# A change to a kernel

A Trainium2 kernel in raw Bass. Each change is traced through the code before it is run; then its result is given, and at the end why.

## The inputs

From the reference program:

~~~python
kernel_name = 'mk_flamingo_gated_d1_seqx_r2_c312c7'
~~~

The reference program's inputs, by name, type and shape:

~~~text
x: float32 [16, 224, 512]
ctx_1024: float32 [16, 750, 512]
g_xattn: float32 [1]
g_ffn: float32 [1]
L0_xattn_Wq: float32 [512, 512]
L0_xattn_Wk: float32 [512, 512]
L0_xattn_Wv: float32 [512, 512]
L0_xattn_Wo: float32 [512, 512]
L0_ffn_w1: float32 [8, 512, 2048]
L0_ffn_b1: float32 [8, 2048]
L0_ffn_w2: float32 [8, 2048, 512]
L0_ffn_b2: float32 [8, 512]
~~~

## The kernel

This version passes the check below. Parts that the changes do not touch are left out, as marked.

~~~python
from contextlib import ExitStack
import concourse.bass as bass
from concourse import mybir
F32 = mybir.dt.float32
F32R = mybir.dt.float32r
I32 = mybir.dt.int32
ALU = mybir.AluOpType
ACT = mybir.ActivationFunctionType
P = 128
HI, LO = 0, 1
TERMS = ((HI, HI), (HI, LO), (LO, HI))
RSQRT_SEED = float(0x5F3759DF)
EPS = 1e-5
def rsqrt_steps(nc, y, v, tmp, var):
    yield lambda: nc.vector.tensor_scalar(v, var, EPS, None, ALU.add)
    yield lambda: nc.vector.tensor_scalar(y.bitcast(I32), v.bitcast(I32), -0.5, RSQRT_SEED, ALU.mult, ALU.add)
    for _ in range(3):
        yield lambda: nc.vector.scalar_tensor_tensor(out=tmp, in0=y, scalar=-0.5, in1=y, op0=ALU.mult, op1=ALU.mult)
        yield lambda: nc.vector.tensor_tensor(tmp, tmp, v, ALU.mult)
        yield lambda: nc.vector.scalar_tensor_tensor(out=y, in0=tmp, scalar=1.5, in1=y, op0=ALU.add, op1=ALU.mult)
RSQRT_STEPS = 11
FOLD_STEPS = 6
MOMENT_STEPS = 3
def flamingo_block(nc, io, scr, out):
    B, L, D = io["x"].shape
    KT = D // P
    S = 3 * io["ctxT"].shape[3] // KT
    HEADS = 4
    HD = P // HEADS
    LT = L // 2
    SC = S // 3
    ST = S // 6
    STEPS = KT * 3
    SCALE = float(HD) ** -0.5
    E, C, _, _ = io["w1"].shape
    FC = 2 * P
    T = B * L // E
    NB = T // L
    COPIES = 3
    TB = 32
    LB = L // TB
    AHEAD = 6
    RING = 6
    VISIT = STEPS // 2
# ... lines 45 to 47 left out
    FILL = [(1, "K", 0), (1, "O", 0), (2, "K", 1), (2, "O", 1), (3, "K", 2), (3, "V", 2),
# ... lines 49 to 51 left out
    FILL_FIRST = [(0, "K", 6), (1, "T", 0), (1, "T", 1), (2, "Q", 0), (3, "Q", 1), (4, "K", 7), (5, "K", 8), (6, "K", 9),
# ... lines 53 to 55 left out
    FILL_LAST = [(0, "K", 0), (0, "K", 1), (1, "K", 2), (1, "O", 0), (2, "K", 3), (2, "V", 2), (3, "O", 1),
                 (3, "V", 3), (4, "V", 4), (5, "V", 5), (6, "K", 4), (7, "K", 5)]
    K_FIRST = {i: n + 1 for n, i in enumerate(i for _, k, i in FILL_FIRST if k == "K")}
    BANK = {(k, i): g % 3 for g, (_, k, i) in enumerate(FILL)}
    BANK_FIRST = {(k, i): g % 3 for g, (_, k, i) in enumerate(FILL_FIRST)}
    BANK_0 = {(k, i): g % 3 for g, (_, k, i) in enumerate(FILL_0)}
    BANK_BESIDE = {(k, i): g % 3 for g, (_, k, i) in enumerate(FILL_LAST)} | {("K", 4): 2, ("K", 5): 2}
    BANK_LAST = {("O", 0): 0, ("O", 1): 1}
    W_HI = {3: (4, 5), 5: (6, 7)}
    W_LO = {0: (2,), 1: (3,), 3: (4, 5), 5: (6, 7)}
    TURNS = {("T", 0): 24, ("Q", 0): 15}
    CTX_HI = {1: 2}
    CTX_LO = {1: 1, 2: 2}
    CTX_SPLITS = {5: 0, 6: 1, 7: 2}
    FOLD_AT = {-1: {7: (0,)}, 0: {6: (0,)}, B - 2: {3: (1,)}, B - 1: {4: (1,)}, B: {10: (1,)}}
    FOLD_USUAL = {3: (1,), 4: (0,)}
    HIDDEN_AT = {7: [(0, 0, 0)], 8: [(0, 0, 1)], 9: [(0, 1, 0)], 10: [(0, 1, 1)], 12: [(1, 0, 0), (1, 0, 1)]}
    def known(b, value):
        return isinstance(b, int) and b == value
    def fills(b):
        if known(b, -1):
            return FILL_FIRST
        if known(b, 0):
            return FILL_0
        if known(b, B - 1):
            return FILL_LAST
        if known(b, B):
            return [f for f in FILL if f[1] == "O"]
        return FILL
    def fills_at(b, s):
        return [(k, i) for t, k, i in fills(b) if t == s]
    def bank_of(b, kind, i):
        if known(b, 0):
            return BANK_0[kind, i]
        if known(b, B - 1):
            return BANK_BESIDE[kind, i]
        return (BANK_FIRST if known(b, -1) else BANK)[kind, i]
    def target(b, kind, i):
        return {"K": b + (i + AHEAD) // STEPS, "V": b + (i < 2), "Q": b + (i < KT), "T": b + 1}.get(kind, b - 1)
    def nth(kind, b, i):
        if kind == "K":
            return K_FIRST[i] if known(b, -1) else STEPS * b + AHEAD + i + 1
        return {"V": 6, "Q": KT, "T": 2, "O": 2}[kind] * target(b, kind, i) + tile_of(kind, i) + 1
    def tile_of(kind, i):
        return i % KT if kind == "Q" else i % 6 if kind == "V" else i
    def step_of(i):
        return (i + AHEAD) % STEPS
    def attends(b):
        return not isinstance(b, int) or 0 <= b < B
    def follows(b):
        return not isinstance(b, int) or b > 0
    def prepares(b, ahead=1):
        return not isinstance(b, int) or b + ahead < B
    def folds_at(b, s):
        return FOLD_AT.get(b, FOLD_USUAL).get(s, ())
    def whiches(b):
        return [w for s in range(STEPS) for w in folds_at(b, s)]
    def nth_fold(b, which):
        return sum(len(whiches(n)) for n in range(-1, b)) + whiches(b).index(which) + 1
    def own(eng):
        eng.nop(nofuse=True)
    def at(eng, sem_, value):
        if not isinstance(value, int) or value > 0:
            eng.wait_ge(sem_, value)
    def alone(eng, sem_, value):
        at(eng, sem_, value)
        own(eng)
    def batches(eng, body):
        body(-1, -1, 1)
        body(0, 0, 0)
        body(1, 0, 1)
        for h in range(1, (B - 2) // 2):
            body(2 * h, h, 0)
            body(2 * h + 1, h, 1)
        body(B - 2, (B - 2) // 2, 0)
        body(B - 1, (B - 2) // 2, 1)
        body(B, B // 2, 0)
    def experts(eng, body):
        body(0)
        body(1)
        with eng.Fori(2, E - 1) as e:
            body(e)
        body(E - 1)
    with ExitStack() as ctx:
        def sb(name, shape, dt=F32):
            return ctx.enter_context(nc.sbuf_tensor(name, shape, dt))
        def sem(name):
            return ctx.enter_context(nc.semaphore(name))
        scores_ps = ctx.enter_context(nc.psum_tensor("scores_ps", [P, HEADS, 512], F32))
        heads_ps = ctx.enter_context(nc.psum_tensor("heads_ps", [P, 512], F32))
        fill_ps = ctx.enter_context(nc.psum_tensor("fill_ps", [P, 3, 512], F32))
        w = {k: sb(f"w{k}", [P, 2, KT, D], F32R) for k in "KQVO"}
        ctx_raw = sb("ctx_raw", [P, 2, KT * SC])
        ctx_hl = sb("ctx_hl", [P, 3, 2, KT, SC], F32R)
        k_stage = sb("k_stage", [P, 3, 2, SC], F32R)
# ... lines 151 to 155 left out
        x_raw = sb("x_raw", [P, 2 * D])
        x_mr = sb("x_mr", [P, 2, L])
        x_res = sb("x_res", [P, KT, L])
        x1T = x_res[:]
        x_t = x_raw[:, 0:KT * L].rearrange("p (t l) -> p t l", t=KT)
# ... lines 161 to 179 left out
        HALF = (KT // 2) * D
# ... lines 181 to 184 left out
        SLOT = HEADS * 2 * L
        assert T <= D and KT * FC == 2 * D == HALF and HALF <= 3 * 2 * SC and 2 * T == 4 * L
        def v_place(par, i):
            return 6 + i if i < 2 and par else i
        def halves_in(slot):
            return min(2 * len(w), -(-SLOT * (slot + 1) // HALF))
        def raw_of(e, m, c):
            if known(e, 0) and m == 1 and c < 2:
                return x_raw[:, 0:HALF] if c == 0 else ctx_raw[:].rearrange("p r s -> p (r s)")[:, 0:HALF]
            if m == 1:
                return v_flat[:, c % 2 * HALF:(c % 2 + 1) * HALF]
            return v_flat[:, 2 * HALF:3 * HALF] if c % 2 == 0 else probs_flat[:, 2 * SLOT:2 * SLOT + HALF]
        def w_tile(e, m, c):
            return raw_of(e, m, c).rearrange("p (t f) -> p t f", t=KT if m == 1 else 2)
        w1 = w["V"][:].rearrange("p a t d -> p (a t d)").rearrange("p (s a t f) -> p s a t f", s=2, a=2, t=KT)
        w2 = w["K"][:].rearrange("p a t d -> p (a t d)").rearrange("p (s a t d) -> p s a t d", s=2, a=2, t=2)
        xt = w["Q"][:].rearrange("p a t d -> p (a t d)")[:, 0:2 * KT * T].rearrange("p (a t l) -> p a t l", a=2, t=KT)
        xt_raw = [ctx_raw[:, r, 0:2 * T].rearrange("p (t l) -> p t l", t=2) for r in range(2)]
        hid = q_stage[:].rearrange("p r h l -> p (r h l)").rearrange("p (k l) -> p k l", k=2).bitcast(F32)
        hid_hl = ctx_hl[:].rearrange("p c a t s -> p (c a t s)")[:, 0:8 * T].rearrange("p (s a k l) -> p s a k l", s=2, a=2, k=2)
        norm = xnT[:].rearrange("p a t l -> p (a t l)")[:, 0:2 * T].rearrange("p (a l) -> p a l", a=2).bitcast(F32)
        q_flat = q_stage[:].rearrange("p r h l -> p (r h) l").bitcast(F32)
        def fold_in(b):
            return x_t if known(b, B) else x1T if b < 1 else q_flat
        outT = probs_flat[:, 0:KT * T].rearrange("p (t l) -> p t l", t=KT)
        resT = probs_flat[:, SLOT:SLOT + KT * T].rearrange("p (t l) -> p t l", t=KT)
        y_ps = scores_ps
        hid_ps = [fill_ps[:, 0, :], fill_ps[:, 1, :], fill_ps[:, 2, :], heads_ps[:]]
        def fill_bank(b, kind, i):
            return scores_ps[:, BANK_LAST[kind, i], :] if known(b, B) else fill_ps[:, bank_of(b, kind, i), :]
        def ctx_chunk(c, a):
            return ctx_hl[:, c, a].rearrange("p t s -> p (t s)")
# ... lines 217 to 225 left out
        s_sq, s_fold, s_part_st, s_gath_in = sem("squares"), sem("fold_step"), sem("part_stored"), sem("gath_in")
# ... lines 227 to 235 left out
        s_k_st = [sem(f"k_stored{r}") for r in range(RING)]
# ... lines 237 to 243 left out
        s_ew_lo = {m: sem(f"w{m}_lo") for m in (1, 2)}
        s_xt_in, s_xt_hi, s_xt_lo = sem("xt_in"), sem("xt_hi"), sem("xt_lo")
        s_b1_in, s_b2_in, s_res_in = sem("b1_in"), sem("b2_in"), sem("res_in")
        s_hid_full, s_gelu, s_h_hi, s_h_lo = sem("hid_full"), sem("gelu_ready"), sem("hid_hi"), sem("hid_lo")
# ... lines 248 to 250 left out
        def chunk_place(par, c):
            return (3 * par + c) % 2
        def chunk_round(h, par, c):
            return 3 * h + (3 * par + c) // 2
        @block.sync
        def _(sp):
            def load_ctx(n, h, par, c):
                alone(sp, s_ctx_lo, 3 * n + c - 1)
                place = chunk_place(par, c)
                sp.dma_start(ctx_raw[:, place], io["ctxT"][bass.ds(n, 1), c].rearrange("a p s -> p (a s)")
                             ).then_inc(s_ctx_in[place], 16)
            def gather_k(n, j):
                r = j % 3
                alone(sp, s_k_st[j % RING], 16 * (2 * n + j // RING + 1))
                alone(sp, s_scores, STEPS * n + j - 2)
                for t, half in enumerate((HI, LO, HI)):
                    sp.dma_start(k_st3[t * HD:(t + 1) * HD, r].bitcast(F32),
                                 scr["k"][j % RING, half].rearrange("(j p) s -> p j s", p=HD)).then_inc(s_k_in[r], 16)
            def gather_q(n, mt):
                r = mt % 2
                alone(sp, s_q_st[mt], 16 * (n + 1))
                alone(sp, s_scores, STEPS * n + 3 * (mt - 2) + 3)
                for t, half in enumerate((HI, HI, LO)):
                    sp.dma_start(q_st3[t * HD:(t + 1) * HD, r].bitcast(F32),
                                 scr["q"][mt, half].rearrange("(j p) l -> p j l", p=HD)).then_inc(s_q_in[r], 16)
            def load_w(n):
                sp.dma_start(w_raw[n], io[f"W{'KQVO'[n // 2]}T"][n % 2]).then_inc(s_w_in[n], 16)
            def body(b, h, par):
                nh, npar = (h, 1) if par == 0 else (h + 1, 0)
                for s in range(STEPS):
# ... lines 281 to 286 left out
                    if prepares(b) and s == 10:
                        gather_q(b + 1, 0)
                    if known(b, B - 1) and s == 0:
                        expert_start()
                    if known(b, B - 1) and s == 5:
                        load_w1(0, 1)
                    if attends(b) and prepares(b) and s in (1, 2, 6):
                        load_ctx(b + 1, nh, npar, {1: 0, 2: 1, 6: 2}[s])
                    if s == {-1: 4, 0: 5}.get(b, 2) and prepares(b, 2):
                        load_xT(b + 2)
                    if known(b, 0) and s == 0:
                        load_sums(-1)
                    if s == (8 if known(b, 0) else 7) and attends(b):
# ... lines 300 to 306 left out
            def load_xT(n):
                if n == 1:
                    alone(sp, full["T"], 2)
                alone(sp, s_x_lo, n - 1)
                sp.dma_start(x_t, io["xT"][bass.ds(n, 1)].rearrange("a p t l -> p (a t) l")).then_inc(s_xT_in, 16)
            def load_mr(n):
                alone(sp, s_x_norm, n - 1)
                alone(sp, s_stat_st, 16 * n)
                for m in range(2):
                    sp.dma_start(x_mr[:, m, :], scr["stat"][n, m * L:(m + 1) * L].partition_broadcast(P)).then_inc(s_mr_in, 16)
            def load_residual(b):
                alone(sp, s_x1T_st, 16 * b)
                alone(sp, s_fold, FOLD_STEPS * nth_fold(b, 1 if b > 0 else 0))
                sp.dma_start(x_res[:], io["xT"][b]).then_inc(s_xr_in, 16)
            def load_sums(b):
                alone(sp, s_part_st, 16 * (b + 2))
                alone(sp, s_tot, b + 1)
                sp.dma_start(gath[:], scr["part"].rearrange("(g i) c -> i g c", i=TB)).then_inc(s_gath_in, 16)
            def load_xt(e):
                if known(e, 0):
                    alone(sp, s_ctx_lo, 3 * B)
                    alone(sp, s_x1T_st, 16 * NB)
                alone(sp, s_xt_lo, 2 * e)
                if known(e, 1):
                    alone(sp, s_x1T_st, 16 * B)
                for half in range(2):
                    for i in range(NB):
                        sp.dma_start(xt_raw[half][:, :, i * L:(i + 1) * L],
                                     scr["x1T"][bass.ds(e * NB + i, 1), :, half * KT // 2:(half + 1) * KT // 2, :]
                                     .rearrange("b p t l -> p (b t) l")).then_inc(s_xt_in, 16)
            def load_norm(e):
                if known(e, 0):
# ... lines 339 to 350 left out
            def load_w1(e, c):
                alone(sp, s_ew_lo[1], C * e + c - 1)
                if known(e, 0) and c == 0:
                    alone(sp, s_x_lo, B - 1)
                if known(e, 0) and c == 1:
                    alone(sp, s_xt_lo, 2)
                if known(e, 0) and c > 1:
                    alone(sp, s_av, STEPS * B)
                sp.dma_start(raw_of(e, 1, c), io["w1"][bass.ds(e, 1), c].rearrange("a p f -> p (a f)")
                             ).then_inc(s_ew_in[1, c % 2], 16)
            def load_w2(e, c):
                alone(sp, s_ew_lo[2], C * e + c - 1)
                if known(e, 0):
                    alone(sp, s_av, STEPS * B)
                sp.dma_start(raw_of(e, 2, c), io["w2"][bass.ds(e, 1), c].rearrange("a p d -> p (a d)")
                             ).then_inc(s_ew_in[2, c % 2], 16)
            def load_b1(e):
                alone(sp, s_gelu, 2 * C * e)
                sp.dma_start(b1[:], io["b1"][bass.ds(e, 1)].rearrange("a p f -> p (a f)")).then_inc(s_b1_in, 16)
            def expert_start():
                load_xt(0)
                load_norm(0)
                load_w1(0, 0)
                load_b1(0)
            def expert(e):
                for c in range(C):
                    if known(e, 0) and c == 0:
                        load_w1(0, 2)
                    if not (known(e, 0) and c < 3):
                        load_w1(e, c)
                    if c == 0 and not known(e, 0):
                        load_b1(e)
                    load_w2(e, c)
                    if known(e, 0) and c == 4:
                        load_sums(B)
                    if c == 2:
                        alone(sp, s_gb2, e)
                        sp.dma_start(b2[:], io["b2"][bass.ds(e, 1)].rearrange("a p f -> p (a f)")).then_inc(s_b2_in, 16)
                    if c == 3 and not known(e, E - 1):
                        load_xt(e + 1)
                        load_norm(e + 1)
                    if c == 5:
                        if known(e, 0):
                            alone(sp, s_x1T_st, 16 * B)
                            alone(sp, s_av, STEPS * B)
                        alone(sp, s_out, KT * e)
                        for i in range(NB):
                            sp.dma_start(resT[:, :, i * L:(i + 1) * L],
                                         scr["x1T"][bass.ds(e * NB + i, 1)].rearrange("b p t l -> p (b t) l")
                                         ).then_inc(s_res_in, 16)
# ... lines 401 to 421 left out
        def _(pool):
# ... lines 423 to 428 left out
            def store_q(b, i):
                n, mt = target(b, "Q", i), i % KT
                alone(pool, done["Q"], nth("Q", b, i))
                at(pool, s_q_in[mt % 2], 16 * COPIES * (2 * n + mt // 2 - 1))
                own(pool)
                pool.dma_start(scr["q"][mt].rearrange("h p l -> p h l"), q_stage[:, mt % 2].bitcast(F32)
                               ).then_inc(s_q_st[mt], 16)
            def store_k(b, i):
                n, j = target(b, "K", i), step_of(i)
                alone(pool, done["K"], nth("K", b, i))
                at(pool, s_k_in[(j - RING) % 3], 16 * COPIES * (4 * n + (j - RING) // 3 + 1))
                own(pool)
                pool.dma_start(scr["k"][j % RING].rearrange("h p s -> p h s"), k_stage[:, j % 3].bitcast(F32)
                               ).then_inc(s_k_st[j % RING], 16)
            def body(b, h, par):
                if known(b, 0):
                    store_stats(-1)
                for s in range(STEPS):
                    for kind, i in fills_at(b, s):
# ... lines 448 to 451 left out
                        if (kind, i) == ("O", 1):
                            alone(pool, s_x1, 2 * b)
                            pool.dma_start(scr["x1T"][b - 1], x1T).then_inc(s_x1T_st, 16)
                    if whiches(b) and s == max(FOLD_AT.get(b, FOLD_USUAL)):
                        store_sums(b)
                    if s == (9 if known(b, 0) else 8) and attends(b):
                        store_stats(b)
            def store_sums(b):
                alone(pool, s_fold, FOLD_STEPS * nth_fold(b, whiches(b)[-1]))
                if b > -1:
                    alone(pool, s_gath_in, 16 * (b + 1))
                pool.dma_start(scr["part"], part[:].rearrange("p w h k -> p (w h k)")).then_inc(s_part_st, 16)
            def store_stats(b):
                alone(pool, s_stat, b + 2)
                pool.dma_start(scr["stat"][b + 2].rearrange("(c i) -> c i", i=TB), st_row[:]).then_inc(s_stat_st, 16)
# ... lines 467 to 474 left out
            for r in range(RING):
                pool.wait_ge(s_k_st[r], 16 * 2 * B)
            for mt in range(KT):
                pool.wait_ge(s_q_st[mt], 16 * B)
            pool.wait_ge(s_stored, 16 * (E - 1))
        @block.tensor
        def _(pe):
            def three_terms(out_, lhsT, rhs, halves=None):
                for kt in range(KT):
                    if halves is not None and kt % (KT // 2) == 0:
                        pe.wait_ge(s_w_lo, halves + 2 * kt // KT + 1)
                    for t, (a, c) in enumerate(TERMS):
                        last = pe.matmul(out_, lhsT(kt, a), rhs(kt, c), start=(kt == 0 and t == 0),
                                         stop=(kt == KT - 1 and t == 2))
                return last
# ... lines 490 to 504 left out
            def scores(b, s):
                mt = s // 3
                slot, r = mt % 2, s % 3
                if s % 3 == 0:
                    pe.wait_ge(s_q_in[slot], 16 * COPIES * (2 * b + mt // 2 + 1))
                pe.wait_ge(s_k_in[r], 16 * COPIES * (4 * b + s // 3 + 1))
                at(pe, s_probs, STEPS * b + s)
                for t in range(2):
                    for j in range(HEADS):
                        last = pe.matmul(scores_ps[0:ST, j, t * L:(t + 1) * L], k_st3[:, r, j, t * ST:(t + 1) * ST],
                                         q_st3[:, slot, j, :], start=True, stop=True)
                last.then_inc(s_scores, 1)
            def heads(b, par, h):
                if h == 0:
                    pe.wait_ge(done["V"], 6 * (b + 1))
                at(pe, s_o_lo, 2 * b + h)
                for mt in (2 * h, 2 * h + 1):
                    cols = slice(mt % 2 * L, (mt % 2 + 1) * L)
                    for pair in range(3):
                        step = 3 * mt + pair
                        pe.wait_ge(s_probs, STEPS * b + step + 1)
                        for t in range(2):
                            for j in range(HEADS):
                                last = pe.matmul(heads_ps[j * HD:(j + 1) * HD, cols],
                                                 v_sb[0:ST, v_place(par, 2 * pair + t), mt * P + j * HD:mt * P + (j + 1) * HD],
                                                 probs[0:ST, step % VISIT, j, t * L:(t + 1) * L],
                                                 start=(pair == 0 and t == 0), stop=(pair == 2 and t == 1))
                        last.then_inc(s_av, 1)
            def fill(b, kind, i):
                bank_free(b, kind, i)
# ... lines 535 to 569 left out
                else:
# ... lines 571 to 574 left out
                    for half in range(2):
                        dt = 2 * i + half
                        last = three_terms(ps[:, half * L:(half + 1) * L],
                                           lambda kt, a: w["O"][:, a, kt, dt * P:(dt + 1) * P], lambda kt, a: oT[:, a, kt, :])
                last.then_inc(full[kind], 1)
            def body(b, h, par):
                for s in range(STEPS):
# ... lines 582 to 590 left out
                        fill(b, kind, i)
                    if known(b, B - 1) or known(b, B) and s == 0:
                        for c, k, half in HIDDEN_AT.get(s + STEPS * (b - B + 1), ()):
                            hidden(0, c, k, (half,))
                    if known(b, B) and s == 3:
                        hidden(0, 1, 1)
                        hidden(0, 2, 0)
                        hidden(0, 2, 1)
            def turns(n):
                for _ in range(n):
                    pe.transpose(heads_ps[:, 0:P], ident[:], ident[:])
            def hidden(e, c, k, halves=(0, 1)):
                slot = c % 2
                if 0 not in halves:
                    hidden_half(e, c, k, 1)
                    return
                if k == 0:
                    pe.wait_ge(s_ew_lo[1], C * e + c + 1)
                    if c == 0:
                        pe.wait_ge(s_xt_lo, 2 * (e + 1))
                bank = 2 * (c % 2) + k
                if known(e, 0) and bank == 3 and c == 1:
                    pe.wait_ge(s_o_lo, 2 * B)
                elif known(e, 0) and c < 2:
                    kind, i = [(kind, i) for _, kind, i in fills(B - 1) if bank_of(B - 1, kind, i) == bank][-1]
                    pe.wait_ge(done[kind], nth(kind, B - 1, i))
                at(pe, s_gelu, 2 * (C * e + c - 2) + k + 1)
                for half in halves:
                    hidden_half(e, c, k, half)
            def hidden_half(e, c, k, half):
                slot, bank = c % 2, 2 * (c % 2) + k
                for kt in range(half * KT // 2, (half + 1) * KT // 2):
                    for t, (a, d) in enumerate(TERMS):
                        last = pe.matmul(hid_ps[bank][:, 0:T], w1[:, slot, a, kt, k * P:(k + 1) * P], xt[:, d, kt, :],
                                         start=(kt == 0 and t == 0), stop=(kt == KT - 1 and t == 2))
                if half == 1:
                    last.then_inc(s_hid_full, 1)
            def y(e, c):
                slot = c % 2
                pe.wait_ge(s_ew_lo[2], C * e + c + 1)
                pe.wait_ge(s_h_lo, C * e + c + 1)
                if c == 0:
                    at(pe, s_out, KT * e)
                    if known(e, 0):
                        pe.wait_ge(s_x1, 2 * B)
                for dt in range(KT):
                    for k in range(2):
                        for t, (a, d) in enumerate(TERMS):
                            last = pe.matmul(y_ps[:, dt, 0:T], w2[:, slot, a, k, dt * P:(dt + 1) * P],
                                             hid_hl[:, slot, d, k, :], start=(c == 0 and k == 0 and t == 0),
                                             stop=(c == C - 1 and k == 1 and t == 2))
                    last.then_inc(s_y, 1)
            def expert(e):
                for c in range(C + 1):
                    for k in range(2):
                        if c < C and not (known(e, 0) and c < 3):
                            hidden(e, c, k)
                    if c > 0:
                        y(e, c - 1)
# ... lines 650 to 654 left out
        def _(act):
            def ctx_hi(n, h, par, c):
                act.wait_ge(s_ctx_in[chunk_place(par, c)], 16 * (chunk_round(h, par, c) + 1))
                at(act, full["K"], STEPS * (n - 1) + 9 + c + 1)
                at(act, full["V"], 6 * (n - 1) + 2 * (c + 1))
                nc.scalar.copy(ctx_chunk(c, HI), ctx_raw[:, chunk_place(par, c)]).then_inc(s_ctx_hi, 1)
            def w_hi(n):
                act.wait_ge(s_w_in[n], 16)
                nc.scalar.copy(w["KQVO"[n // 2]][:, HI, (n % 2) * KT // 2:(n % 2 + 1) * KT // 2, :],
                               w_raw_3d[n]).then_inc(s_w_hi, 1)
            def sigmoid(b, s):
                act.wait_ge(s_scores, STEPS * b + s + 1)
                at(act, s_av, STEPS * b + s - VISIT + 1)
                if known(b, 0) and s < VISIT:
                    act.wait_ge(s_w_lo, halves_in(s))
                nc.scalar.activation(probs[0:ST, s % VISIT], scores_ps[0:ST, :, 0:2 * L], ACT.Sigmoid,
                                     scale=SCALE).then_inc(s_probs, 1)
            def o_hi(b, h):
                act.wait_ge(s_av, STEPS * b + VISIT * (h + 1))
                if h == 0:
                    at(act, full["O"], 2 * b)
                nc.scalar.copy(oT[:, HI, 2 * h:2 * h + 2, :], heads_ps[:, 0:2 * L].rearrange("p (t l) -> p t l", l=L)
                               ).then_inc(s_o_hi, 1)
            def leave(b, kind, i):
# ... lines 679 to 686 left out
                elif kind == "K":
                    j = step_of(i)
                    at(act, s_k_st[(j - 3) % RING], 16 * (2 * n + (j - 3) // RING + 1))
                    nc.scalar.copy(k_stage[:, j % 3, HI, :], ps[:, 0:SC]).then_inc(hi["K"], 1)
                elif kind == "Q":
                    mt = i % KT
                    at(act, s_q_st[(mt - 2) % KT], 16 * (n + mt // 2))
                    if i == 0 and b > 0 and whiches(b):
                        act.wait_ge(s_fold, FOLD_STEPS * nth_fold(b, whiches(b)[-1]))
                    nc.scalar.copy(q_stage[:, i % 2, HI, :], ps[:, 0:L]).then_inc(hi["Q"], 1)
                else:
                    raise AssertionError("values leave by leave_v")
            def square(b, which):
                k = nth_fold(b, which)
                if which == 0:
                    act.wait_ge(s_xT_in, 16 * (b + 2))
                else:
                    act.wait_ge(s_x1, 2 * b)
                if known(b, B):
                    act.wait_ge(s_ew_lo[1], 1)
                elif b > 0:
                    for mt in range(KT):
                        act.wait_ge(s_q_st[mt], 16 * (b + 1))
                at(act, s_fold, FOLD_STEPS * (k - 1))
                nc.scalar.activation(fold_in(b), x_t if which == 0 else x1T, ACT.Square).then_inc(s_sq, 1)
            def leave_v(b, par, i):
                act.wait_ge(full["V"], nth("V", b, i))
                at(act, s_av, STEPS * b)
                nc.scalar.copy(v_sb[0:ST, v_place(1 - par if i < 2 else par, i % 6), :], fill_bank(b, "V", i)[0:ST, :]).then_inc(done["V"], 1)
            def body(b, h, par):
                nh, npar = (h, 1) if par == 0 else (h + 1, 0)
                for s in range(STEPS):
# ... lines 719 to 732 left out
                    if s == (4 if known(b, 0) else 1) and attends(b) and prepares(b):
                        act.wait_ge(s_x_norm, b + 1)
                        act.wait_ge(full["Q"], KT * (b + 1))
                        nc.scalar.copy(xnT[:, HI], x_t).then_inc(s_x_hi, 1)
                    if known(b, -1):
                        for which in folds_at(b, s):
# ... lines 739 to 744 left out
                            act.wait_ge(s_g_in, 32)
                            nc.scalar.activation(gate[:], g_in[:], ACT.Tanh).then_inc(s_gate, 1)
                    elif s in CTX_SPLITS and attends(b) and prepares(b):
                        ctx_hi(b + 1, nh, npar, CTX_SPLITS[s])
                    if known(b, B - 1):
                        if s == 3:
                            xt_hi(0)
                        if s == 5:
                            e_hi(0, 1, 0)
                        if s == 7:
                            e_hi(0, 1, 1)
                        if s == 11:
                            gelu(0, 0)
                    if known(b, B) and s == 2:
                        e_hi(0, 1, 2)
                        e_hi(0, 2, 0)
                    if known(b, B) and s == 10:
                        e_hi(0, 2, 1)
                        gelu(0, 1)
                        square(B, 1)
            def xt_hi(e):
                at(act, s_hid_full, 2 * C * e)
                if known(e, 0):
                    act.wait_ge(full["Q"], 4 * B)
                for half in range(2):
                    act.wait_ge(s_normed, 2 * e + half + 1)
                    nc.scalar.copy(xt[:, HI, 2 * half:2 * half + 2, :], xt_raw[half]).then_inc(s_xt_hi, 1)
            def e_hi(e, m, c):
                slot = c % 2
                act.wait_ge(s_ew_in[m, slot], 16 * (C // 2 * e + c // 2 + 1))
                if known(e, 0) and c == 0:
                    act.wait_ge(full["V"] if m == 1 else full["K"], (6 if m == 1 else 12) * B)
                if m == 1:
                    at(act, s_hid_full, 2 * (C * e + c - 1))
                    nc.scalar.copy(w1[:, slot, HI], w_tile(e, 1, c)).then_inc(s_ew_hi[1], 1)
                else:
                    at(act, s_y, KT * (C * e + c - 1))
                    nc.scalar.copy(w2[:, slot, HI], w_tile(e, 2, c)).then_inc(s_ew_hi[2], 1)
            def gelu(e, c):
                if c == 0:
                    act.wait_ge(s_b1_in, 16 * (e + 1))
                    if known(e, 0):
                        for mt in range(KT):
                            act.wait_ge(s_q_st[mt], 16 * B)
                at(act, s_h_lo, C * e + c)
                for k in range(2):
                    act.wait_ge(s_hid_full, 2 * (C * e + c) + k + 1)
                    nc.scalar.activation(hid[:, k, :], hid_ps[2 * (c % 2) + k][:, 0:T], ACT.Gelu_apprx_tanh,
                                         bias=b1[:, 2 * c + k:2 * c + k + 1]).then_inc(s_gelu, 1)
            def expert(e):
                first = known(e, 0)
                if not first:
                    xt_hi(e)
                    e_hi(e, 1, 0)
                for c in range(2 if first else 0, C):
                    if c + 1 < C:
                        e_hi(e, 1, c + 1)
                    e_hi(e, 2, c)
                    gelu(e, c)
# ... lines 804 to 810 left out
        def _(dve):
            def ctx_lo(n, par, c):
                dve.wait_ge(s_ctx_hi, 3 * n + c + 1)
                nc.vector.tensor_tensor(ctx_chunk(c, LO), ctx_raw[:, chunk_place(par, c)], ctx_chunk(c, HI).bitcast(F32),
                                        ALU.subtract).then_inc(s_ctx_lo, 1)
            def w_lo(n):
                dve.wait_ge(s_w_hi, n + 1)
                part = w["KQVO"[n // 2]][:, :, (n % 2) * KT // 2:(n % 2 + 1) * KT // 2, :]
                nc.vector.tensor_tensor(part[:, LO], w_raw_3d[n], part[:, HI].bitcast(F32),
                                        ALU.subtract).then_inc(s_w_lo, 1)
            def rsqrt(done_, k, var, y, tmp):
                for i, step in enumerate(rsqrt_steps(nc, var, y, tmp, var)):
                    step().then_inc(done_, 1)
                    dve.wait_ge(done_, k + i + 1)
            def ln_first():
# ... lines 826 to 834 left out
                for t in range(2):
                    last = nc.vector.tensor_scalar(x_rows[:, t, :], x_rows[:, t, :], mv[:, 0, t:t + 1],
                                                   mv[:, 1, t:t + 1], ALU.subtract, ALU.mult)
                last.then_inc(s_xn, 1)
            def fold(b, which):
                k = FOLD_STEPS * (nth_fold(b, which) - 1)
                src = x_t if which == 0 else x1T
                t = fold_in(b)
                pair = t.rearrange("p (w h) l -> p w h l", h=2)
                if known(b, -1):
                    dve.wait_ge(s_clear, 2)
                dve.wait_ge(s_sq, nth_fold(b, which))
                nc.vector.tensor_tensor(t[:, 0:2], t[:, 0:2], t[:, 2:4], ALU.add).then_inc(s_fold, 1)
                dve.wait_ge(s_fold, k + 1)
                nc.vector.tensor_tensor(t[:, 2:4], src[:, 0:2], src[:, 2:4], ALU.add).then_inc(s_fold, 1)
                dve.wait_ge(s_fold, k + 2)
                nc.vector.tensor_tensor(pair[:, :, 0], pair[:, :, 0], pair[:, :, 1], ALU.add).then_inc(s_fold, 1)
                dve.wait_ge(s_fold, k + 3)
                for h in range(2):
                    nc.vector.transpose(pair[:, h, 1], pair[:, h, 0]).then_inc(s_fold, 1)
                if b > -1:
                    dve.wait_ge(s_part_st, 16 * (b + 1))
                dve.wait_ge(s_fold, k + 5)
                nc.vector.tensor_reduce(part[:, which], pair[:, :, 1].rearrange("p w (k i) -> p w k i", i=TB),
                                        axis=mybir.AxisListType.X, op=ALU.add).then_inc(s_fold, 1)
            def moments(b):
                k = b + 1
# ... lines 862 to 883 left out
            def x_norm(n):
                dve.wait_ge(s_xT_in, 16 * n)
                dve.wait_ge(s_mr_in, 32 * n)
                bc = [x_mr[:, m, :].unsqueeze(1).broadcast_to([P, KT, L]) for m in range(2)]
                nc.vector.tensor_tensor(x_t, x_t, bc[0], ALU.subtract).then_inc(s_x_cent, 1)
                dve.wait_ge(s_x_cent, n)
                nc.vector.tensor_tensor(x_t, x_t, bc[1], ALU.mult).then_inc(s_x_norm, 1)
            def x_lo(n):
                dve.wait_ge(s_x_hi, n)
                nc.vector.tensor_tensor(xnT[:, LO], x_t, xnT[:, HI].bitcast(F32), ALU.subtract).then_inc(s_x_lo, 1)
            def o_lo(b, h):
                dve.wait_ge(s_o_hi, 2 * b + h + 1)
                nc.vector.tensor_tensor(oT[:, LO, 2 * h:2 * h + 2, :], heads_ps[:, 0:2 * L].rearrange("p (t l) -> p t l", l=L),
                                        oT[:, HI, 2 * h:2 * h + 2, :].bitcast(F32), ALU.subtract).then_inc(s_o_lo, 1)
# ... lines 898 to 923 left out
            def body(b, h, par):
                nh, npar = (h, 1) if par == 0 else (h + 1, 0)
                for s in range(STEPS):
# ... lines 927 to 948 left out
                    if s == (9 if known(b, 0) else 8) and attends(b):
                        moments(b)
                    if known(b, B - 1):
                        if s == 2:
                            normalise(0)
                        if s == 3:
                            xt_lo(0)
                        if s == 5:
                            e_lo(0, 1, 0)
                        if s == 7:
                            e_lo(0, 1, 1)
                    if known(b, B) and s == 2:
                        split_hidden(0, 0)
                        e_lo(0, 1, 2)
                        e_lo(0, 2, 0)
                    if known(b, B) and s == 10:
                        e_lo(0, 2, 1)
                        split_hidden(0, 1)
                        fold(B, 1)
            def xt_lo(e):
                for half in range(2):
                    dve.wait_ge(s_xt_hi, 2 * e + half + 1)
                    nc.vector.tensor_tensor(xt[:, LO, 2 * half:2 * half + 2, :], xt_raw[half],
                                            xt[:, HI, 2 * half:2 * half + 2, :].bitcast(F32), ALU.subtract
                                            ).then_inc(s_xt_lo, 1)
            def e_lo(e, m, c):
                slot = c % 2
                wm = w1 if m == 1 else w2
                dve.wait_ge(s_ew_hi[m], C * e + c + 1)
                nc.vector.tensor_tensor(wm[:, slot, LO], w_tile(e, m, c), wm[:, slot, HI].bitcast(F32), ALU.subtract
                                        ).then_inc(s_ew_lo[m], 1)
            def split_hidden(e, c):
                slot = c % 2
                dve.wait_ge(s_gelu, 2 * (C * e + c + 1))
                at(dve, s_y, KT * (C * e + c - 1))
                if known(e, 0) and c == 0:
                    dve.wait_ge(full["K"], 12 * B)
                    dve.wait_ge(full["V"], 6 * B)
                nc.vector.tensor_copy(hid_hl[:, slot, HI], hid).then_inc(s_h_hi, 1)
                dve.wait_ge(s_h_hi, C * e + c + 1)
                nc.vector.tensor_tensor(hid_hl[:, slot, LO], hid, hid_hl[:, slot, HI].bitcast(F32), ALU.subtract
                                        ).then_inc(s_h_lo, 1)
            def normalise(e):
                dve.wait_ge(s_xt_in, 16 * 2 * NB * (e + 1))
                dve.wait_ge(s_norm_in, 32 * NB * (e + 1))
                bc = [norm[:, m, :].unsqueeze(1).broadcast_to([P, KT // 2, T]) for m in range(2)]
                for half in range(2):
                    nc.vector.tensor_tensor(xt_raw[half], xt_raw[half], bc[0], ALU.subtract).then_inc(s_centred, 1)
                for half in range(2):
                    dve.wait_ge(s_centred, 2 * e + half + 1)
                    nc.vector.tensor_tensor(xt_raw[half], xt_raw[half], bc[1], ALU.mult).then_inc(s_normed, 1)
            def add_bias(e):
                dve.wait_ge(s_b2_in, 16 * (e + 1))
                nc.vector.tensor_scalar(gb2[:], b2[:], gate[:, 1:2], None, ALU.mult).then_inc(s_gb2, 1)
                dve.wait_ge(s_gb2, e + 1)
                dve.wait_ge(s_res_in, 16 * NB * (e + 1))
                for dt in range(KT):
                    nc.vector.tensor_scalar(resT[:, dt, :], resT[:, dt, :], gb2[:, dt:dt + 1], None, ALU.add
                                            ).then_inc(s_res, 1)
            def leave_y(e):
                at(dve, s_stored, 16 * e)
                if known(e, 0):
                    dve.wait_ge(s_av, STEPS * B)
                for dt in range(KT):
                    dve.wait_ge(s_y, KT * (C * (e + 1) - 1) + dt + 1)
                    dve.wait_ge(s_res, KT * e + dt + 1)
                    nc.vector.scalar_tensor_tensor(out=outT[:, dt, :], in0=y_ps[:, dt, 0:T], scalar=gate[:, 1:2],
                                                   in1=resT[:, dt, :], op0=ALU.mult, op1=ALU.add).then_inc(s_out, 1)
            def expert(e):
                first = known(e, 0)
                if not first:
                    xt_lo(e)
                    e_lo(e, 1, 0)
                    leave_y(e - 1)
                for c in range(2 if first else 0, C):
                    if c + 1 < C:
                        e_lo(e, 1, c + 1)
                    e_lo(e, 2, c)
                    split_hidden(e, c)
                    if first and c == 5:
                        moments(B)
                    if c == 5 and not known(e, E - 1):
                        normalise(e + 1)
                    if c == 6:
                        add_bias(e)
# ... lines 1034 to 1040 left out
def build(nc, io, out):
    B, L, D = io["x"].shape
    S = 3 * io["ctxT"].shape[3] * 128 // D
    scr = {
        "k": nc.dram_tensor("k_scr", (6, 2, 128, S // 3), F32).ap(),
        "q": nc.dram_tensor("q_scr", (4, 2, 128, L), F32).ap(),
        "x1T": nc.dram_tensor("x1T_scr", (B, 128, D // 128, L), F32).ap(),
        "part": nc.dram_tensor("part_scr", (128, 4 * (L // 32)), F32).ap(),
        "stat": nc.dram_tensor("stat_scr", (B + 3, 32 * 32), F32).ap(),
    }
    flamingo_block(nc, io, scr, out)
def kernel(x, ctx_1024, g_xattn, g_ffn, L0_xattn_Wq, L0_xattn_Wk, L0_xattn_Wv, L0_xattn_Wo, L0_ffn_w1, L0_ffn_b1,
# ... lines 1053 to 1057 left out
    E, F = L0_ffn_b1.shape
    D = L0_ffn_b2.shape[1]
    B, S, _ = ctx_1024.shape
    def halves(wt):
        return np.asarray(wt).T.reshape(2, 2, 128, D).transpose(0, 2, 1, 3).reshape(2, 128, 2 * D)
    laid = {
# ... lines 1064 to 1079 left out
    for name, a in laid.items():
        a = np.ascontiguousarray(np.asarray(a))
        arrays[f"{name}_in"] = a
        io[name] = nc.dram_tensor(f"{name}_in", a.shape, mb.dt.from_np(a.dtype), kind="ExternalInput").ap()
    out = nc.dram_tensor("out", (E, 128, D // 128, x.shape[0] * x.shape[1] // E), mb.dt.from_np(np.asarray(x).dtype), kind="ExternalOutput").ap()
# ... lines 1085 to 1089 left out
~~~

## The check

Each version is built for the chip and then run in the instruction-level simulator with its race detector on. The run must end, and the outputs must be finite and agree with the reference within bounds. A version can fail by a data race, a semaphore race, a deadlock, NaN or inf, wrong values, a read of memory that it has not written, or a refusal by the build. The simulator fills memory that was never written with NaN and refuses most reads of bytes that still belong to an earlier tile.

## Change 1, to the kernel above

~~~diff
--- before.py
+++ after.py
@@ -69,7 +69,8 @@
     CTX_SPLITS = {5: 0, 6: 1, 7: 2}
     FOLD_AT = {-1: {7: (0,)}, 0: {6: (0,)}, B - 2: {3: (1,)}, B - 1: {4: (1,)}, B: {10: (1,)}}
     FOLD_USUAL = {3: (1,), 4: (0,)}
-    HIDDEN_AT = {7: [(0, 0, 0)], 8: [(0, 0, 1)], 9: [(0, 1, 0)], 10: [(0, 1, 1)], 12: [(1, 0, 0), (1, 0, 1)]}
+    HIDDEN_AT = {7: [(0, 0, 0)], 8: [(0, 0, 1), (0, 1, 0)], 9: [(0, 1, 1), (1, 0, 0)], 10: [(1, 0, 1)],
+                 12: [(2, 0, 0), (2, 0, 1)]}
     def known(b, value):
         return isinstance(b, int) and b == value
     def fills(b):
@@ -189,8 +190,10 @@
         def halves_in(slot):
             return min(2 * len(w), -(-SLOT * (slot + 1) // HALF))
         def raw_of(e, m, c):
-            if known(e, 0) and m == 1 and c < 2:
-                return x_raw[:, 0:HALF] if c == 0 else ctx_raw[:].rearrange("p r s -> p (r s)")[:, 0:HALF]
+            if known(e, 0) and m == 1 and c < 3:
+                return ctx_raw[:].rearrange("p r s -> p (r s)")[:, 0:HALF] if c == 1 else x_raw[:, 0:HALF]
+            if known(e, 0) and m == 2 and c == 0:
+                return k_stage[:].rearrange("p r h s -> p (r h s)")[:, 0:HALF].bitcast(F32)
             if m == 1:
                 return v_flat[:, c % 2 * HALF:(c % 2 + 1) * HALF]
             return v_flat[:, 2 * HALF:3 * HALF] if c % 2 == 0 else probs_flat[:, 2 * SLOT:2 * SLOT + HALF]
@@ -205,7 +208,9 @@
         norm = xnT[:].rearrange("p a t l -> p (a t l)")[:, 0:2 * T].rearrange("p (a l) -> p a l", a=2).bitcast(F32)
         q_flat = q_stage[:].rearrange("p r h l -> p (r h) l").bitcast(F32)
         def fold_in(b):
-            return x_t if known(b, B) else x1T if b < 1 else q_flat
+            if known(b, B):
+                return ctx_raw[:, 0, 0:KT * L].rearrange("p (t l) -> p t l", l=L)
+            return x1T if b < 1 else q_flat
         outT = probs_flat[:, 0:KT * T].rearrange("p (t l) -> p t l", t=KT)
         resT = probs_flat[:, SLOT:SLOT + KT * T].rearrange("p (t l) -> p t l", t=KT)
         y_ps = scores_ps
@@ -290,6 +295,10 @@
                         expert_start()
                     if known(b, B - 1) and s == 5:
                         load_w1(0, 1)
+                    if known(b, B - 1) and s == 7:
+                        load_w1(0, 2)
+                    if known(b, B - 1) and s == 10:
+                        load_w2(0, 0)
                     if attends(b) and prepares(b) and s in (1, 2, 6):
                         load_ctx(b + 1, nh, npar, {1: 0, 2: 1, 6: 2}[s])
                     if s == {-1: 4, 0: 5}.get(b, 2) and prepares(b, 2):
@@ -329,6 +338,7 @@
                 alone(sp, s_xt_lo, 2 * e)
                 if known(e, 1):
                     alone(sp, s_x1T_st, 16 * B)
+                    alone(sp, s_fold, FOLD_STEPS * nth_fold(B, 1))
                 for half in range(2):
                     for i in range(NB):
                         sp.dma_start(xt_raw[half][:, :, i * L:(i + 1) * L],
@@ -354,13 +364,16 @@
                     alone(sp, s_x_lo, B - 1)
                 if known(e, 0) and c == 1:
                     alone(sp, s_xt_lo, 2)
-                if known(e, 0) and c > 1:
+                if known(e, 0) and c > 2:
                     alone(sp, s_av, STEPS * B)
                 sp.dma_start(raw_of(e, 1, c), io["w1"][bass.ds(e, 1), c].rearrange("a p f -> p (a f)")
                              ).then_inc(s_ew_in[1, c % 2], 16)
             def load_w2(e, c):
                 alone(sp, s_ew_lo[2], C * e + c - 1)
-                if known(e, 0):
+                if known(e, 0) and c == 0:
+                    for r in range(RING):
+                        alone(sp, s_k_st[r], 16 * 2 * B)
+                elif known(e, 0):
                     alone(sp, s_av, STEPS * B)
                 sp.dma_start(raw_of(e, 2, c), io["w2"][bass.ds(e, 1), c].rearrange("a p d -> p (a d)")
                              ).then_inc(s_ew_in[2, c % 2], 16)
@@ -374,13 +387,14 @@
                 load_b1(0)
             def expert(e):
                 for c in range(C):
-                    if known(e, 0) and c == 0:
-                        load_w1(0, 2)
-                    if not (known(e, 0) and c < 3):
+                    if known(e, 0) and c == 1:
+                        load_w1(0, 3)
+                    if not (known(e, 0) and c < 4):
                         load_w1(e, c)
                     if c == 0 and not known(e, 0):
                         load_b1(e)
-                    load_w2(e, c)
+                    if not (known(e, 0) and c == 0):
+                        load_w2(e, c)
                     if known(e, 0) and c == 4:
                         load_sums(B)
                     if c == 2:
@@ -594,7 +608,6 @@
                             hidden(0, c, k, (half,))
                     if known(b, B) and s == 3:
                         hidden(0, 1, 1)
-                        hidden(0, 2, 0)
                         hidden(0, 2, 1)
             def turns(n):
                 for _ in range(n):
@@ -623,8 +636,8 @@
                     for t, (a, d) in enumerate(TERMS):
                         last = pe.matmul(hid_ps[bank][:, 0:T], w1[:, slot, a, kt, k * P:(k + 1) * P], xt[:, d, kt, :],
                                          start=(kt == 0 and t == 0), stop=(kt == KT - 1 and t == 2))
-                if half == 1:
-                    last.then_inc(s_hid_full, 1)
+                if half == 1 and not (known(e, 0) and (c, k) == (2, 0)):
+                    last.then_inc(s_hid_full, 2 if known(e, 0) and (c, k) == (2, 1) else 1)
             def y(e, c):
                 slot = c % 2
                 pe.wait_ge(s_ew_lo[2], C * e + c + 1)
@@ -703,7 +716,7 @@
                 else:
                     act.wait_ge(s_x1, 2 * b)
                 if known(b, B):
-                    act.wait_ge(s_ew_lo[1], 1)
+                    act.wait_ge(s_ew_lo[1], 2)
                 elif b > 0:
                     for mt in range(KT):
                         act.wait_ge(s_q_st[mt], 16 * (b + 1))
@@ -748,25 +761,26 @@
                         ctx_hi(b + 1, nh, npar, CTX_SPLITS[s])
                     if known(b, B - 1):
                         if s == 3:
-                            xt_hi(0)
+                            xt_hi(0, (0,))
                         if s == 5:
+                            xt_hi(0, (1,))
                             e_hi(0, 1, 0)
                         if s == 7:
                             e_hi(0, 1, 1)
+                        if s == 10:
+                            e_hi(0, 1, 2)
                         if s == 11:
                             gelu(0, 0)
-                    if known(b, B) and s == 2:
-                        e_hi(0, 1, 2)
-                        e_hi(0, 2, 0)
+                            e_hi(0, 2, 0)
                     if known(b, B) and s == 10:
+                        square(B, 1)
+                        gelu(0, 1)
                         e_hi(0, 2, 1)
-                        gelu(0, 1)
-                        square(B, 1)
-            def xt_hi(e):
+            def xt_hi(e, halves=(0, 1)):
                 at(act, s_hid_full, 2 * C * e)
                 if known(e, 0):
                     act.wait_ge(full["Q"], 4 * B)
-                for half in range(2):
+                for half in halves:
                     act.wait_ge(s_normed, 2 * e + half + 1)
                     nc.scalar.copy(xt[:, HI, 2 * half:2 * half + 2, :], xt_raw[half]).then_inc(s_xt_hi, 1)
             def e_hi(e, m, c):
@@ -952,21 +966,25 @@
                         if s == 2:
                             normalise(0)
                         if s == 3:
-                            xt_lo(0)
+                            xt_lo(0, (0,))
                         if s == 5:
+                            xt_lo(0, (1,))
                             e_lo(0, 1, 0)
                         if s == 7:
                             e_lo(0, 1, 1)
-                    if known(b, B) and s == 2:
+                    if known(b, B - 1):
+                        if s == 10:
+                            e_lo(0, 1, 2)
+                        if s == 11:
+                            e_lo(0, 2, 0)
+                    if known(b, B) and s == 0:
                         split_hidden(0, 0)
-                        e_lo(0, 1, 2)
-                        e_lo(0, 2, 0)
                     if known(b, B) and s == 10:
+                        fold(B, 1)
+                        split_hidden(0, 1)
                         e_lo(0, 2, 1)
-                        split_hidden(0, 1)
-                        fold(B, 1)
-            def xt_lo(e):
-                for half in range(2):
+            def xt_lo(e, halves=(0, 1)):
+                for half in halves:
                     dve.wait_ge(s_xt_hi, 2 * e + half + 1)
                     nc.vector.tensor_tensor(xt[:, LO, 2 * half:2 * half + 2, :], xt_raw[half],
                                             xt[:, HI, 2 * half:2 * half + 2, :].bitcast(F32), ALU.subtract
~~~

### Trace

1. Diff in order.
 - HIDDEN_AT: moves chunk 1 earlier and adds chunk 2, k=0, at step 12 (step 0 of body B).
 - raw_of: expert 0's w1 chunk 2 goes to x_raw and its w2 chunk 0 to k_stage.
 - fold_in(B): x_t becomes ctx_raw row 0.
 - SP: load_w1(0,2) at step 7 and load_w2(0,0) at step 10 of body B-1; load_xt(1) gains an s_fold wait; the guards of load_w1 and load_w2 change; expert(0) loads are regrouped.
 - PE: hidden(0,2,0) leaves step 3 of B; the s_hid_full increments become 0 for (2,0) and 2 for (2,1).
 - ACT: square waits for s_ew_lo[1] of 2; xt_hi is split; e_hi(0,1,2) and e_hi(0,2,0) move earlier; step 10 of B is reordered.
 - DVE: the matching moves for xt_lo, e_lo, split_hidden and fold.

2. Does s_hid_full still mean what its waiters assume? PE order is (0,0), (0,1), (1,0), (2,0), (1,1), (2,1). The counter reads 1, 2, 3, 3, 4, 6. gelu(0,0) waits for 1 and 2. gelu(0,1) waits for 3 and 4, met by (1,0) and (1,1). gelu(0,2) waits for 5 and 6, both met by the jump, after both matmul groups. e_hi(0,1,3) waits for 2*(3-1)=4, so chunk 1 is finished in slot 1. e_hi(0,1,4) waits for 6, so chunk 2 is finished in slot 0. Expert 1 starts at 2*C as before. All increments are on one engine, and the Trainium skill's TensorE page states that matmuls complete in program order.

3. Is `then_inc(s_hid_full, 2 ...)` legal? The Trainium skill's overview lists compute semaphores as incrementing by 1. No printed compute instruction uses another value. `then_inc` takes the amount as an argument, and DMA uses pass 16. Whether the builder refuses 2 on a matmul is not shown. This remains a residual H risk.

4. PSUM banks for hidden. In FILL_LAST the last user of bank 0 is V5, of bank 1 V3, and of bank 2 K5, since K4 and K5 are overridden to 2. (1,0) at step 9 uses bank 2 and waits done["K"] at 12(B-1)+6+5+1=12B. K5 is filled at step 7, so that wait concerns earlier PE work. (2,0) uses bank 0 and waits s_gelu at 2*0+0+1=1, the read of bank 0 by gelu(0,0). (2,1) waits for 2. Body B's O fills use scores_ps, not fill_ps. Bank 3 waits s_o_lo at 2B as before. The two halves of an accumulation group never share their bank with a new start between them.

5. x_raw for chunk 2. `alone(sp, s_ew_lo[1], C * e + c - 1)` is a wait for 1, so chunk 0, the former content, has been read by ACT and DVE. The other former late user was fold_in(B)=x_t, now moved away. Readers of chunk 2 wait s_ew_in[1,0] at 32. The second load is issued only after the first was consumed, so the increments cannot mix. w1 slot 0 is rewritten after s_hid_full 2, that is after both chunk-0 groups.

6. k_stage for w2 chunk 0. The printed assert gives HALF <= 3*2*SC, the row length of k_stage, so it fits. Who still reads k_stage? The stores to scr["k"] do; gathers write k_st3. The load waits every s_k_st[r] for 32*B, the total also used at the pool's end: 12 tiles per batch over 6 ring entries gives 2 per entry. Each store waits done["K"], so the HI and LO writes are also finished. e_hi(0,2,0) waits the load at 16 and full["K"] at 12B before overwriting w["K"]; e_lo follows through s_ew_hi[2].

7. ctx_raw as fold scratch. Chunk 1 was there; square waits s_ew_lo[1] of 2, so both reads are over. KT*L equals 2*T, which the assert relates and xt_raw already indexes in a row, so bounds hold. fold reads x1T and this scratch; its first wait is s_sq. The next writer is load_xt(1), now waiting FOLD_STEPS*nth_fold(B,1), the last increment of fold(B,1). No other expert-0 load touches ctx_raw between.

8. Does the split xt_lo make a cycle? load_w1(0,1) at SP step 5 waits s_xt_lo 2, now raised at DVE step 5 instead of 3. That needs ACT step 5, hence scores up to about step 5, hence gathers already placed before it on SP. The gather placement is in the left-out SP lines, so the lead is not visible; gather_k waits only for scores j-3, which fits a lead. load_w1(0,2) at step 7 waits DVE step 5. load_w2(0,0) at step 10 waits stores of K5, filled at step 7. None of these needs SP's later issues on the printed lines.

9. ACT against PE. ACT step 10 waits s_hid_full 2 from PE step 9, a one-step lag like that of gelu at 11 after PE step 10 before the change. PE step 9 then waits s_ew_lo[1] 2 from DVE step 7. PE at step 12 waits s_ew_lo[1] 3 from DVE step 10, which needs ACT step 10. ACT step 11 e_hi(0,2,0) waits SP step 10; DVE step 11 follows. No return edge appears.

10. Body B tail. split_hidden(0,0) at step 0 waits s_gelu 2 and full K and V, so ctx_hl is free. At step 10 ACT runs square, gelu(0,1), e_hi(0,2,1) and DVE runs fold, split_hidden(0,1), e_lo(0,2,1): matching orders. gelu(0,1) waits s_h_lo 1, raised at step 0. fold needs store_sums(B-1), which needs load_sums through B-2, before expert(0). load_xt(1) at c=3 waits fold, which does not need load_sums(B) at c=4.

11. Regrouped loads: c=1 issues w1 chunk 3 then w2 chunk 1; chunk 4 onward follows the loop. Chunk 3 waits s_ew_lo[1] 2 and s_av 12B before taking v_flat; w2 chunk 1 has the same s_av wait before probs_flat. No chunk is lost or doubled: w1 0, 1, 2 in body B-1, 3 at c=1, 4 on in the loop; w2 0 in the body, 1 on in the loop.

12. Weighing: every reused buffer has a wait covering its last reader, and the counts agree. The riskiest new access is the w2 chunk 0 load into k_stage, closed by `alone(sp, s_k_st[r], 16 * 2 * B)`. Remaining doubts are the increment by 2 and hidden queue positions. The forecast is a pass.

Verdict before the run: it passes the check (chance of passing: 79 in 100).

### Result

The version passed the check. It also gave the right result on a Trainium2 chip.

## Why change 1 passed

A near version deadlocked:

~~~text
DeadlockException: Deadlock detected!
simulate(): machine quiescent with 5 timeline(s) still parked — deadlock:
  Core 0: PE waits for SP, SP waits for PE.
  The program has branches, so an instruction said to be still to come may never run.
  Core 0: PE is stuck at I-13535 (EventSemaphore, just before kernel.py:528): k_in1 (Sem151) is 3024 and must be >= 3072. SP I-2308 (DMACopy, kernel.py:272) would add 16, but comes 7 instructions after I-2297, where SP is stuck; 2 more instructions would add to it.
[cut]
~~~

From that version to this one:

~~~diff
--- before.py
+++ after.py
@@ -365,5 +365,5 @@
                 if known(e, 0) and c == 1:
                     alone(sp, s_xt_lo, 2)
-                if known(e, 0) and c > 1:
+                if known(e, 0) and c > 2:
                     alone(sp, s_av, STEPS * B)
                 sp.dma_start(raw_of(e, 1, c), io["w1"][bass.ds(e, 1), c].rearrange("a p f -> p (a f)")
~~~

The easiest place to break was the early `load_w1(0, 2)`, issued by SP at `s == 7` of body B-1. The guard now reads `if known(e, 0) and c > 2:`, so this load skips `alone(sp, s_av, STEPS * B)`.

The near version differs only in having `c > 1`, which holds SP until every heads step has finished. Heads wait for `s_probs`, sigmoid waits for `s_scores`, and scores wait for K gathers that SP itself issues. The message shows that cycle. PE needs k_in1 at 3072 = 48 * 64, which by the code is step 10, counted from 0, of batch 15 (`4 * b + s // 3 + 1` = 64, `s % 3` = 1). It has 3024, and the first of the three DMAs that would add the missing 48 comes 7 instructions after I-2297, where SP is stuck. The printed part of the message does not name SP's semaphore, but it says that SP waits for PE, and the one wait that the near version adds is on s_av, which PE raises.

Dropping the wait is safe because `raw_of` now puts chunk 2 in `x_raw[:, 0:HALF]`, not `v_flat`. Its last reader is ordered by `alone(sp, s_ew_lo[1], C * e + c - 1)`, a wait for 1, and the fold scratch moved to ctx_raw. Chunk 3, which does use v_flat, keeps the s_av wait at `expert(0)`. The rule, that a queue may not wait for work needing its own later instructions, comes from the code and the message.

The trace in hindsight. The forecast was right. Steps 5 and 8 decided it: chunk 2's buffer is covered by `s_ew_lo[1]` at 1, and "load_w1(0,2) at step 7 waits DVE step 5". Neither step tests the dropped s_av wait, whose presence alone deadlocks the near version; step 11 mentions s_av only for chunk 3 and w2 chunk 1.

Step 8 is false in "gather_k waits only for scores j-3": gather_k also waits `alone(sp, s_k_st[j % RING], ...)`, for the stored K tile. Step 8 also rests on the left-out gather placement.

The result settles the doubts of steps 3 and 12: the increment by 2 was accepted and ran, and the hidden queue positions made no cycle.

To carry over. When a load is moved earlier on a queue that also issues gathers, check that each wait it keeps can be met without that queue's later instructions, and that each wait it drops protected only a buffer it no longer uses.
